# A change to a kernel

A Trainium2 kernel in Tile for eight cores. Each change is traced through the code before it is run; then its result is given, and at the end why.

## The inputs

From the reference program:

~~~python
kernel_name = 'mk_seq_postln_d1_jaxref_r8_c03fac'
~~~

The reference program's inputs, by name, type and shape, before any split over the cores:

~~~text
L0_attn_x: bfloat16 [1, 2048, 128]
L0_attn_Wq: bfloat16 [128, 128]
L0_attn_Wk: bfloat16 [128, 128]
L0_attn_Wv: bfloat16 [128, 256]
L0_attn_Wg: bfloat16 [128, 256]
L0_attn_Wgk1: bfloat16 [128, 16]
L0_attn_Wgk2: bfloat16 [16, 128]
L0_attn_bgk2: bfloat16 [128]
L0_attn_Wo: bfloat16 [256, 128]
L0_attn_g_norm_weight: bfloat16 [64]
L0_ffn_Wr: bfloat16 [128, 8]
L0_ffn_br: bfloat16 [8]
L0_ffn_W1: bfloat16 [8, 128, 512]
L0_ffn_b1: bfloat16 [8, 512]
L0_ffn_W2: bfloat16 [8, 512, 128]
L0_ffn_b2: bfloat16 [8, 128]
~~~

## The kernel

This version passes the check below. Lines that stand in the diff are not repeated here, as marked.

~~~python
import concourse.bass as bass
from concourse import mybir
from concourse.masks import make_identity
ACT = mybir.ActivationFunctionType
OP = mybir.AluOpType
BF = mybir.dt.bfloat16
F32 = mybir.dt.float32
U16 = mybir.dt.uint16
ET = mybir.EngineType
def input_shard_spec():
    return {"L0_attn_x": (None, ("core_a", "core_b", "hbm"), None)}
def kernel(tc, ins, outs):
    nc = tc.nc
    PE, DV, SC, GP, SY = nc.tensor, nc.vector, nc.scalar, nc.gpsimd, nc.sync
# ... lines 15 to 21 stand in the diff
            return psp.tile(shape, dt, name=name, tag="ps")
        SC.preload_act_table_set("natural_log_exp_and_others")
        xn = T([128, 2, 128], BF, "xn")
        SY.dma_start(out=xn[:], in_=x[0].rearrange("(p t) d -> p t d", t=2))
        wg1 = T([128, 16], BF, "wg1")
        SC.dma_start(out=wg1[:], in_=ins["L0_attn_Wgk1"][:, :])
        wg2 = T([17, 128], BF, "wg2")
        SY.dma_start(out=wg2[0:16, :], in_=ins["L0_attn_Wgk2"][:, :])
        SC.dma_start(out=wg2[16:17, :], in_=ins["L0_attn_bgk2"][:].unsqueeze(0))
        wkv = T([128, 384], BF, "wkv")
        SY.dma_start(out=wkv[:, 0:128], in_=ins["L0_attn_Wk"][:, :])
        SY.dma_start(out=wkv[:, 128:384], in_=ins["L0_attn_Wv"][:, :])
        wq = T([128, 128], BF, "wq")
        SY.dma_start(out=wq[:], in_=ins["L0_attn_Wq"][:, :])
        wg = T([128, 256], BF, "wg")
        SY.dma_start(out=wg[:], in_=ins["L0_attn_Wg"][:, :])
        wo = T([128, 2, 128], BF, "wo")
        SY.dma_start(out=wo[:], in_=ins["L0_attn_Wo"].rearrange("(j p) d -> p j d", p=128))
        w1 = T([128, 8, 512], BF, "w1")
        w2 = T([128, 8, 4, 128], BF, "w2")
        w1d = ins["L0_ffn_W1"].rearrange("e d h -> d e h")
        w2d = ins["L0_ffn_W2"].rearrange("e (p c) d -> p e c d", c=4)
        SY.dma_start(out=w1[:, 0:4], in_=w1d[:, 0:4])
        gw = T([128, 1], BF, "gw")
        for j in range(2):
            SY.dma_start(out=gw[64 * j:64 * j + 64, :], in_=ins["L0_attn_g_norm_weight"][:].unsqueeze(1))
        wr = T([128, 8], BF, "wr")
        SY.dma_start(out=wr[:], in_=ins["L0_ffn_Wr"][:, :])
        br = T([128, 8], BF, "br")
        SY.dma_start(out=br[:], in_=ins["L0_ffn_br"][:].unsqueeze(0).broadcast_to([128, 8]))
        b1 = T([128, 8, 4], BF, "b1")
        SY.dma_start(out=b1[:], in_=ins["L0_ffn_b1"].rearrange("e (p c) -> p e c", c=4))
        b2 = T([8, 128], BF, "b2")
        SY.dma_start(out=b2[:], in_=ins["L0_ffn_b2"][:, :])
        late = [SY.dma_start(out=w2[:, 0:4], in_=w2d[:, 0:4]),
                SY.dma_start(out=w1[:, 4:8], in_=w1d[:, 4:8]),
# ... lines 58 to 273 stand in the diff
            rl = [T([128, 256], F32, f"rl{t}") for t in range(2)]
            rs = [T([128, 2, 128], BF, f"rs{t}") for t in range(2)]
# ... lines 276 to 282 stand in the diff
            x1b = T([128, 2, 128], BF, "x1b")
            x1lt = T([128, 2, 128], BF, "x1lt")
# ... lines 285 to 317 stand in the diff
            mx = T([128, 2, 8], F32, "mx")
            ix = T([128, 2, 8], mybir.dt.uint32, "ix")
            ixf = T([128, 2, 2], F32, "ixf")
            ww = T([128, 2, 2], F32, "ww")
            ed = T([128, 2], F32, "ed")
            we = T([128, 2, 8], F32, "we")
            wt2 = T([128, 2, 8], F32, "wt2")
            web = T([128, 2, 8], BF, "web")
            wtb = T([8, 2, 128], BF, "wtb")
            acc = T([128, 2, 128], F32, "acc")
# ... lines 328 to 334 stand in the diff
                    for k2 in range(2):
# ... lines 336 to 342 stand in the diff
            def ffn2(e):
                py[e] = PS([128, 2, 128], name="py")
                for t in range(2):
                    for c in range(4):
                        PE.matmul(py[e][:, t, :], lhsT=hb[e][:, c, 128 * t:128 * t + 128], rhs=w2[:, e, c, :], start=(c == 0), stop=(c == 3))
            def comb(e):
                for t in range(2):
                    DV.scalar_tensor_tensor(acc[:, t, :], py[e][:, t, :], we[:, t, e:e + 1], acc[:, t, :], OP.mult, OP.add)
            def router_scores():
                psc[0] = PS([128, 2, 8], name="psc")
                for t in range(2):
                    PE.transpose(px1[t][:, 1, :], x1l[:, t, :], idb[:])
                    SC.copy(x1lt[:, t, :], px1[t][:, 1, :])
                for t in range(2):
                    PE.matmul(psc[0][:, t, :], lhsT=x1b[:, t, :], rhs=wr[:], start=True, stop=False)
                    PE.matmul(psc[0][:, t, :], lhsT=x1lt[:, t, :], rhs=wr[:], start=False, stop=True)
            def router_pick():
                DV.tensor_tensor(scr[:], psc[0][:], br[:].unsqueeze(1).broadcast_to([128, 2, 8]), OP.add)
                for t in range(2):
                    DV.max(mx[:, t, :], scr[:, t, :])
                    DV.max_index(ix[:, t, :], mx[:, t, :], scr[:, t, :])
                DV.tensor_tensor(ed[:], mx[:, :, 1], mx[:, :, 0], OP.subtract)
                SC.activation(ed[:], ed[:], ACT.Exp)
                DV.tensor_copy(ixf[:], ix[:, :, 0:2])
# ... lines 367 to 375 stand in the diff
                pwt = PS([8, 2, 128], BF, name="pwt")
                for t in range(2):
                    PE.transpose(pwt[:, t, :], web[:, t, :], idb[:])
                DV.tensor_copy(wtb[:], pwt[:])
                pb2 = PS([128, 2, 128], name="pb2")
# ... lines 381 to 416 stand in the diff
~~~

## The check

Each version is built for the chip and then run in the instruction-level simulator with its race detector on. The run must end, and the outputs must be finite and agree with the reference within bounds. A version can fail by a data race, a semaphore race, a deadlock, NaN or inf, wrong values, a read of memory that it has not written, or a refusal by the build. The simulator fills memory that was never written with NaN and refuses most reads of bytes that still belong to an earlier tile. Tile gives a tile its slot at its first write; tiles of one tag take their slots in the order in which the code first writes them, while other ready work may be reordered; a deadlock over slots is found when the kernel is built.

## Change 1, to the kernel above

~~~diff
--- before.py
+++ after.py
@@ -15,7 +15,7 @@
     x, out = ins["L0_attn_x"], outs[0]
     def sync_dep(frm, to, why):
         tc.add_manual_dep(frm.ins, to.ins.name, mybir.DependencyInfo(mybir.DependencyClass.Sync, mybir.DependencyReason.DATA), reason=why)
-    with tc.sbuf_pool(name="sb", bufs=1) as sb, tc.sbuf_pool(name="wk", bufs=4) as wk, tc.psum_pool(name="ps", bufs=8) as psp:
+    with tc.sbuf_pool(name="sb", bufs=1) as sb, tc.sbuf_pool(name="wk", bufs=4) as wk, tc.psum_pool(name="psd", bufs=1) as psd, tc.psum_pool(name="ps", bufs=7) as psp:
         def T(shape, dt, name):
             return sb.tile(shape, dt, name=name)
         def PS(shape, dt=F32, name="p"):
@@ -58,216 +58,243 @@
                 SY.dma_start(out=w2[:, 4:8], in_=w2d[:, 4:8])]
         idb = T([128, 128], BF, "idb")
         make_identity(nc, idb[:])
+        def tril(shape, op, val, name, base=0, cm=1, pat=None, dt=BF):
+            m = T(shape, dt, name)
+            GP.memset(m[:], val)
+            GP.affine_select(out=m[:], in_=m[:], pattern=pat, compare_op=op, fill=0.0, base=base, channel_multiplier=cm)
+            return m
+        U = tril([128, 128], OP.is_ge, 1.0, "U", cm=-1, pat=[[1, 128]])
         r1 = T([17, 256], BF, "r1")
         GP.memset(r1[:], 1.0)
-        U = T([128, 128], BF, "U")
-        GP.memset(U[:], 1.0)
-        GP.affine_select(out=U[:], in_=U[:], pattern=[[1, 128]], compare_op=OP.is_ge, fill=0.0, base=0, channel_multiplier=-1)
-        lst = T([128, 128], BF, "lst")
-        GP.memset(lst[:], 1.0)
-        GP.affine_select(out=lst[:], in_=lst[:], pattern=[[-1, 128]], compare_op=OP.is_gt, fill=0.0, base=0, channel_multiplier=1)
+        nlst = tril([128, 128], OP.is_gt, -1.0, "nlst", pat=[[-1, 128]])
+        nones = T([128, 128], BF, "nones")
+        GP.memset(nones[:], -1.0)
+        lst = tril([128, 128], OP.is_gt, 1.0, "lst", pat=[[-1, 128]])
         ones = T([128, 128], BF, "ones")
         GP.memset(ones[:], 1.0)
-        bo = T([128, 128], BF, "bo")
-        GP.memset(bo[:], 0.0)
-        GP.memset(bo[0:64, 0:64], 1.0 / 64)
-        GP.memset(bo[64:128, 64:128], 1.0 / 64)
-        cm = T([128, 8, 4, 16], BF, "cm")
-        GP.memset(cm[:], 1.0)
-        GP.affine_select(out=cm[:], in_=cm[:], pattern=[[16, 8], [0, 4], [1, 16]], compare_op=OP.is_ge, fill=0.0, base=0, channel_multiplier=-1)
         hm = T([128, 4, 64], BF, "hm")
         GP.memset(hm[:], 0.0)
         for h in range(4):
             GP.memset(hm[32 * h:32 * h + 32, h, :], 1.0)
-        at = T([128, 2, 8, 4, 16], BF, "at")
-        GP.memset(at[:], 0.0)
-        zz = T([1, 512], BF, "zz")
-        GP.memset(zz[:], 0.0)
-        eps = T([128, 1], F32, "eps")
-        GP.memset(eps[:], 1e-5)
-        io8 = T([128, 8], F32, "io8")
-        GP.iota(io8[:], pattern=[[1, 8]], base=0, channel_multiplier=0, allow_small_or_imprecise_dtypes=True)
+        cm = tril([128, 8, 4, 16], OP.is_ge, 1.0, "cm", cm=-1, pat=[[16, 8], [0, 4], [1, 16]])
+        at = [T([128, 8, 4, 16], BF, f"at{t}") for t in range(2)]
+        for t in range(2):
+            GP.memset(at[t][:], 0.0)
         one1 = T([1, 128], F32, "one1")
         GP.memset(one1[:], 1.0)
         big = T([1, 16], F32, "big")
         GP.memset(big[:, 0:8], 0.0)
         GP.memset(big[:, 8:16], 1.0e6)
-        lt8 = T([8, 8], F32, "lt8")
-        GP.memset(lt8[:], 1.0)
-        GP.affine_select(out=lt8[:], in_=lt8[:], pattern=[[-1, 8]], compare_op=OP.is_gt, fill=0.0, base=0, channel_multiplier=1)
-        st8 = T([8, 8], F32, "st8")
-        GP.memset(st8[:], 1.0)
-        GP.affine_select(out=st8[:], in_=st8[:], pattern=[[1, 8]], compare_op=OP.is_gt, fill=0.0, base=0, channel_multiplier=-1)
+        lt8 = tril([8, 8], OP.is_gt, 1.0, "lt8", pat=[[-1, 8]], dt=F32)
+        st8 = tril([8, 8], OP.is_gt, 1.0, "st8", cm=-1, pat=[[1, 8]], dt=F32)
+        eps = T([128, 1], F32, "eps")
+        GP.memset(eps[:], 1e-5)
+        f40 = T([128, 1], F32, "f40")
+        GP.memset(f40[:], 40.0)
+        bo = T([128, 128], BF, "bo")
+        GP.memset(bo[:], 0.0)
+        GP.memset(bo[0:64, 0:64], 1.0 / 64)
+        GP.memset(bo[64:128, 64:128], 1.0 / 64)
+        io8 = T([128, 8], F32, "io8")
+        GP.iota(io8[:], pattern=[[1, 8]], base=0, channel_multiplier=0, allow_small_or_imprecise_dtypes=True)
         wos = T([128, 2, 128], BF, "wos")
         GP.tensor_scalar(wos[:], wo[:], gw[:], None, OP.mult)
         MA = T([128, 512], BF, "MA")
         MB = T([128, 4, 128], BF, "MB")
         MAk = MA[:, 0:256].rearrange("p (i j) -> p i j", i=4)
+        zd = T([128, 512], BF, "zd")
+        pdum = psd.tile([128, 512], F32, name="pdum")
         msgt = T([1, 128], F32, "msgt")
         msg = T([128, 64], BF, "msg")
         evt = T([8, 128], F32, "evt")
         every = T([128, 8, 64], BF, "every")
+        def warm(*ns):
+            for n in ns:
+                PE.matmul(pdum[:, 0:n], lhsT=zd[:, 0:128], rhs=zd[:, 0:n], start=True, stop=True)
+        def exp16(o, i):
+            SC.activation(o, i, ACT.Exp, scale=-1.0 / 16)
         with tc.manual_schedule(engines={ET.PE, ET.Activation, ET.DVE}):
+            DV.memset(zd[:], 0.0)
             DV.memset(MA[:, 0:256], 0.0)
             DV.memset(MB[:], 0.0)
+            warm(512, 512, 512, 256)
             px = [PS([128, 128], BF, name=f"px{t}") for t in range(2)]
             for t in range(2):
                 PE.transpose(px[t][:], xn[:, t, :], idb[:])
+            warm(128, 128, 128)
             xt = T([128, 128, 2], BF, "xt")
             xtf = xt[:].rearrange("d p t -> d (p t)")
             DV.tensor_copy(xt[:, :, 0], px[0][:])
             SC.copy(xt[:, :, 1], px[1][:])
-            pr = PS([16, 256])
-            PE.matmul(pr[:], lhsT=wg1[:], rhs=xtf, start=True, stop=True)
-            DV.tensor_copy(r1[0:16, 0:128], pr[:, 0:128])
-            SC.copy(r1[0:16, 128:256], pr[:, 128:256])
-            pz = PS([128, 2, 128])
+            pr = [PS([16, 128], name=f"pr{b}") for b in range(2)]
+            for b in range(2):
+                PE.matmul(pr[b][:], lhsT=wg1[:], rhs=xtf[:, 128 * b:128 * b + 128], start=True, stop=True)
+            warm(128, 128)
+            DV.tensor_copy(r1[0:16, 0:128], pr[0][:])
+            SC.copy(r1[0:16, 128:256], pr[1][:])
+            pz = PS([128, 2, 128], name="pz")
             for b in range(2):
                 PE.matmul(pz[:, b, :], lhsT=r1[:, 128 * b:128 * b + 128], rhs=wg2[:], start=True, stop=True)
-            za = T([128, 256], F32, "za")
-            zm = T([128, 256], F32, "zm")
-            pzf = pz[:].rearrange("p a b -> p (a b)")
-            SC.activation(za[:], pzf, ACT.Abs)
-            DV.tensor_scalar(zm[:], pzf, -160.0, 0.0, OP.max, OP.min)
-            SC.activation(za[:], za[:], ACT.Exp, scale=-1.0)
-            SC.activation(za[:], za[:], ACT.Ln, bias=1.0)
-            pkv = []
-            kv = T([128, 2, 384], BF, "kv")
-            for b in range(2):
-                p = PS([128, 384], name=f"pkv{b}")
-                PE.matmul(p[:], lhsT=xtf[:, 128 * b:128 * b + 128], rhs=wkv[:], start=True, stop=True)
-                pkv.append(p)
-            pqk = PS([128, 2, 256])
-            PE.matmul(pqk[:, 0, :], lhsT=wq[:], rhs=xtf, start=True, stop=True)
-            PE.matmul(pqk[:, 1, :], lhsT=wkv[:, 0:128], rhs=xtf, start=True, stop=True)
-            DV.tensor_copy(kv[:, 0, :], pkv[0][:])
             for i in range(4):
                 n = 16 * (i + 1)
                 DV.tensor_tensor(MAk[:, i, 0:n], U[:, 16 * i + 7:16 * i + 8].broadcast_to([128, n]), U[:, 0:n], OP.subtract)
+            za = T([128, 2, 128], F32, "za")
+            zab = T([128, 2, 128], BF, "zab")
+            zm = T([128, 2, 128], BF, "zm")
+            SC.activation(za[:], pz[:], ACT.Abs)
+            SC.activation(za[:], za[:], ACT.Exp, scale=-1.0)
+            SC.activation(zab[:], za[:], ACT.Ln, bias=1.0)
+            DV.tensor_scalar(zm[:], pz[:], -160.0, 0.0, OP.max, OP.min)
+            pkv = [PS([128, 384], name=f"pkv{b}") for b in range(2)]
+            kv = T([128, 2, 384], BF, "kv")
+            for b in range(2):
+                PE.matmul(pkv[b][:], lhsT=xtf[:, 128 * b:128 * b + 128], rhs=wkv[:], start=True, stop=True)
+            DV.tensor_copy(kv[:, 0, :], pkv[0][:])
+            pq, pk = PS([128, 256], name="pq"), PS([128, 256], name="pk")
+            PE.matmul(pk[:], lhsT=wkv[:, 0:128], rhs=xtf, start=True, stop=True)
+            PE.matmul(pq[:], lhsT=wq[:], rhs=xtf, start=True, stop=True)
+            prv = PS([128, 3, 128], name="prv")
+            def sums(src, l, o, first):
+                kw = dict(start=first, stop=not first, skip_group_check=True)
+                PE.matmul(prv[:, 0, :], lhsT=l[:], rhs=src[:, 0, :], **kw)
+                PE.matmul(prv[:, 1, :], lhsT=l[:], rhs=src[:, 1, :], **kw)
+                PE.matmul(prv[:, 2, :], lhsT=l[:], rhs=src[:, 0, :], **kw)
+                PE.matmul(prv[:, 0, :], lhsT=o[:], rhs=src[:, 1, :], start=False, stop=not first, skip_group_check=True)
+            sums(zm, nlst, nones, True)
+            sums(zab, lst, ones, False)
             sp = T([128, 2, 128], BF, "sp")
-            DV.tensor_tensor(sp[:].rearrange("p a b -> p (a b)"), za[:], zm[:], OP.subtract)
-            prv = PS([128, 384])
-            PE.matmul(prv[:, 0:128], lhsT=lst[:], rhs=sp[:, 0, :], start=True, stop=False)
-            PE.matmul(prv[:, 0:128], lhsT=ones[:], rhs=sp[:, 1, :], start=False, stop=True)
-            PE.matmul(prv[:, 128:256], lhsT=lst[:], rhs=sp[:, 1, :], start=True, stop=True)
-            PE.matmul(prv[:, 256:384], lhsT=lst[:], rhs=sp[:, 0, :], start=True, stop=True)
-            ptot = PS([1, 128])
+            DV.tensor_tensor(sp[:], zab[:], zm[:], OP.subtract)
+            SC.copy(kv[:, 1, :], pkv[1][:])
+            ptot = PS([1, 128], name="ptot")
             for b in range(2):
                 PE.matmul(ptot[:], lhsT=ones[:, 0:1], rhs=sp[:, b, :], start=(b == 0), stop=(b == 1))
             erv = T([128, 3, 128], BF, "erv")
-            ervf = erv[:].rearrange("p a b -> p (a b)")
-            SC.activation(ervf[:, 0:256], prv[:, 0:256], ACT.Exp, scale=-1.0 / 16)
-            SC.activation(ervf[:, 256:384], prv[:, 256:384], ACT.Exp, scale=-1.0 / 16)
+            exp16(erv[:, 0:2, :], prv[:, 0:2, :])
+            kr = T([128, 3, 128], BF, "kr")
+            kt = T([128, 256], BF, "kt")
+            DV.tensor_copy(kt[:], pk[:])
             DV.tensor_copy(msgt[:], ptot[:])
-            DV.tensor_copy(kv[:, 1, :], pkv[1][:])
-            kr = T([128, 3, 128], BF, "kr")
             DV.tensor_tensor(kr[:, 0:2, :], erv[:, 0:2, :], kv[:, :, 0:128], OP.mult)
-            pS = PS([128, 2, 64])
+            exp16(erv[:, 2, :], prv[:, 2, :])
+            def mm_M(t, part):
+                p = PS([128, 512], name=f"pM{t}{part}")
+                PE.matmul(p[:], lhsT=sp[:, t, :], rhs=(MB[:].rearrange("p a b -> p (a b)") if part else MA[:]), start=True, stop=True)
+                return p
+            for i in range(4):
+                n = 16 * (i + 5)
+                DV.tensor_tensor(MB[:, i, 0:n], U[:, 16 * i + 71:16 * i + 72].broadcast_to([128, n]), U[:, 0:n], OP.subtract)
+            pS = PS([128, 64], name="pS")
             for b in range(2):
                 for h in range(4):
-                    PE.matmul(pS[32 * h:32 * h + 32, 0, :], lhsT=kr[:, b, 32 * h:32 * h + 32], rhs=kv[:, b, 128 + 64 * h:192 + 64 * h],
+                    PE.matmul(pS[32 * h:32 * h + 32, :], lhsT=kr[:, b, 32 * h:32 * h + 32], rhs=kv[:, b, 128 + 64 * h:192 + 64 * h],
                               start=(b == 0), stop=(b == 1), tile_position=(0, 32 * h))
-            DV.tensor_copy(msg[:], pS[:, 0, :])
+            DV.tensor_copy(msg[:], pS[:])
             with tc.collective(replica_groups=[list(range(8))], shared_outs=[evt[:], every[:]], sems=2) as cc:
                 s0, s1 = cc.sems
                 inc0 = cc.remote_dma_broadcast_einops(evt[:], msgt[:], remote_sem=s0, repeat="R p f -> S (R p) f")
                 inc1 = cc.remote_dma_broadcast_einops(every[:], msg[:], remote_sem=s1, repeat="R p f -> S p R f")
                 cc.wait_inc(s0, inc0, acquire=[evt[:]])
                 cc.wait_inc(s1, inc1, acquire=[every[:]])
-            pid = DV.partition_id()
-            tri = T([8, 8], F32, "tri")
-            DV.tensor_tensor(tri[:], lt8[:], st8[:, bass.ds(pid, 1)].broadcast_to([8, 8]), OP.mult)
-            bigr = T([1, 8], F32, "bigr")
-            DV.tensor_copy(bigr[:], big[:, bass.ds(8 - pid, 8)])
-            for i in range(4):
-                n = 16 * (i + 5)
-                DV.tensor_tensor(MB[:, i, 0:n], U[:, 16 * i + 71:16 * i + 72].broadcast_to([128, n]), U[:, 0:n], OP.subtract)
-            DV.tensor_tensor(MA[:, 256:384].rearrange("p (i j) -> p i j", i=8), U[:].rearrange("p (i j) -> p i j", i=8),
-                             U[:, 7::16].unsqueeze(2).broadcast_to([128, 8, 16]), OP.subtract)
-            DV.tensor_copy(MA[:, 384:512], U[:])
-            DV.tensor_tensor(kr[:, 2, :], erv[:, 2, :], kv[:, 0, 0:128], OP.mult)
             SCL = 32.0 ** -0.5
             qs = T([128, 256], BF, "qs")
-            DV.tensor_scalar(qs[:], pqk[:, 0, :], SCL, None, OP.mult)
-            kt = T([128, 256], BF, "kt")
-            DV.tensor_copy(kt[:], pqk[:, 1, :])
-            for h in range(4):
-                PE.matmul(pS[32 * h:32 * h + 32, 1, :], lhsT=kr[:, 2, 32 * h:32 * h + 32], rhs=kv[:, 0, 128 + 64 * h:192 + 64 * h],
-                          start=True, stop=True, tile_position=(0, 32 * h))
-            pMA, pMB = [], []
-            for t in range(2):
-                pa_, pb_ = PS([128, 512], name=f"pMA{t}"), PS([128, 512], name=f"pMB{t}")
-                PE.matmul(pa_[:], lhsT=sp[:, t, :], rhs=MA[:], start=True, stop=True)
-                PE.matmul(pb_[:], lhsT=sp[:, t, :], rhs=MB[:].rearrange("p a b -> p (a b)"), start=True, stop=True)
-                pMA.append(pa_)
-                pMB.append(pb_)
-            stb = T([128, 4, 64], BF, "stb")
-            DV.tensor_tensor(stb[:], pS[:, 1, :].unsqueeze(1).broadcast_to([128, 4, 64]), hm[:], OP.mult)
             eA = [T([128, 512], BF, f"eA{t}") for t in range(2)]
             eB = [T([128, 4, 128], BF, f"eB{t}") for t in range(2)]
+            qh = [T([128, 8, 16], BF, f"qh{t}") for t in range(2)]
             qbd = [T([128, 8, 4, 16], BF, f"qbd{t}") for t in range(2)]
             khe = [T([128, 4, 64], BF, f"khe{t}") for t in range(2)]
             kho = [T([128, 4, 128], BF, f"kho{t}") for t in range(2)]
+            stb = T([128, 4, 64], BF, "stb")
             qi = T([128, 256], BF, "qi")
-            qc1 = T([128, 128], BF, "qc1")
-            pat = [None, None]
-            po = PS([128, 2, 256], name="po")
-            for t in range(2):
-                SC.activation(eA[t][:], pMA[t][:], ACT.Exp, scale=-1.0 / 16)
-                SC.activation(eB[t][:].rearrange("p a b -> p (a b)"), pMB[t][:], ACT.Exp, scale=-1.0 / 16)
+            qc = T([128, 256], BF, "qc")
+            po = [PS([128, 2, 128], name=f"po{t}") for t in range(2)]
+            def ex(t, p0, p1):
+                exp16(eA[t][:], p0[:])
+                exp16(eB[t][:].rearrange("p a b -> p (a b)"), p1[:])
+            def qk(t):
                 tk = slice(128 * t, 128 * t + 128)
-                qh = T([128, 8, 16], BF, f"qh{t}")
-                DV.tensor_tensor(qh[:].rearrange("p a b -> p (a b)"), qs[:, tk], eA[t][:, 256:384], OP.mult)
-                DV.tensor_tensor(qbd[t][:], qh[:].unsqueeze(2).broadcast_to([128, 8, 4, 16]), hm[:, :, 0:16].unsqueeze(1).broadcast_to([128, 8, 4, 16]), OP.mult)
+                DV.tensor_tensor(qh[t][:].rearrange("p a b -> p (a b)"), qs[:, tk], eA[t][:, 256:384], OP.mult)
+                DV.tensor_tensor(qbd[t][:], qh[t][:].unsqueeze(2).broadcast_to([128, 8, 4, 16]), hm[:, :, 0:16].unsqueeze(1).broadcast_to([128, 8, 4, 16]), OP.mult)
                 DV.tensor_tensor(khe[t][:], eA[t][:, 0:256].rearrange("p (i j) -> p i j", i=4), kt[:, 128 * t:128 * t + 64].unsqueeze(1).broadcast_to([128, 4, 64]), OP.mult)
                 DV.tensor_tensor(kho[t][:], eB[t][:], kt[:, tk].unsqueeze(1).broadcast_to([128, 4, 128]), OP.mult)
-                DV.tensor_tensor(qi[:, tk], qs[:, tk], eA[t][:, 384:512], OP.mult)
-                pat[t] = PS([128, 8, 4, 16], name=f"pat{t}")
+            def scores(t):
+                pe_, po_ = PS([64, 4, 4, 16], name=f"pate{t}"), PS([128, 4, 4, 16], name=f"pato{t}")
                 for i in range(4):
-                    PE.matmul(pat[t][0:64, i], lhsT=khe[t][:, i, :], rhs=qbd[t][:, i], start=True, stop=True)
+                    PE.matmul(pe_[:, i], lhsT=khe[t][:, i, :], rhs=qbd[t][:, i], start=True, stop=True)
                 for i in range(4):
-                    PE.matmul(pat[t][:, 4 + i], lhsT=kho[t][:, i, :], rhs=qbd[t][:, 4 + i], start=True, stop=True)
-                if t == 0:
-                    PE.matmul(po[:].rearrange("p a b -> p (a b)"), lhsT=zz[:, 0:128], rhs=zz[:], start=True, stop=True)
-                DV.copy_predicated(at[0:64, t, 0:4], cm[0:64, 0:4].bitcast(U16), pat[t][0:64, 0:4])
-                DV.copy_predicated(at[:, t, 4:8], cm[:, 4:8].bitcast(U16), pat[t][:, 4:8])
-                for h in range(4):
-                    h0 = 64 * (h % 2)
-                    PE.matmul(po[h0:h0 + 64, h // 2, tk], lhsT=kv[:, t, 128 + 64 * h:192 + 64 * h], rhs=at[:, t, :, h, :], start=False, stop=True, skip_group_check=True)
-            DV.tensor_scalar(qc1[:], qi[:, 128:256], eA[0][:, 511:512], None, OP.mult)
+                    PE.matmul(po_[:, i], lhsT=kho[t][:, i, :], rhs=qbd[t][:, 4 + i], start=True, stop=True)
+                return pe_, po_
+            def mask(t, pats):
+                DV.copy_predicated(at[t][0:64, 0:4], cm[0:64, 0:4].bitcast(U16), pats[0][:])
+                DV.copy_predicated(at[t][:, 4:8], cm[:, 4:8].bitcast(U16), pats[1][:])
+            def intra(b):
+                for t in range(2):
+                    for h in range(4):
+                        h0 = 64 * (h % 2)
+                        PE.matmul(po[t][h0:h0 + 64, h // 2, 64 * b:64 * b + 64], lhsT=kv[:, b, 128 + 64 * h:192 + 64 * h],
+                                  rhs=at[b][:, :, h, t::2], start=True, stop=False, skip_group_check=True)
+            pg = [PS([128, 256], name=f"pg{j}") for j in range(2)]
+            sg = [T([128, 256], F32, f"sg{j}") for j in range(2)]
+            gt = T([128, 2, 256], BF, "gt")
+            pM00 = mm_M(0, 0)
+            DV.tensor_scalar(qs[:], pq[:], SCL, None, OP.mult)
+            pM01 = mm_M(0, 1)
+            ex(0, pM00, pM01)
+            DV.tensor_tensor(kr[:, 2, :], erv[:, 2, :], kv[:, 0, 0:128], OP.mult)
+            qk(0)
+            pM10 = mm_M(1, 0)
+            pM11 = mm_M(1, 1)
+            ex(1, pM10, pM11)
+            pP = PS([128, 64], name="pP")
+            for h in range(4):
+                PE.matmul(pP[32 * h:32 * h + 32, :], lhsT=kr[:, 2, 32 * h:32 * h + 32], rhs=kv[:, 0, 128 + 64 * h:192 + 64 * h],
+                          start=True, stop=True, tile_position=(0, 32 * h))
+            pats0 = scores(0)
             for j in range(2):
-                PE.matmul(po[:, j, 128:256], lhsT=stb[:, 2 * j:2 * j + 2, :].rearrange("p a b -> p (a b)"), rhs=qi[:, 128:256], start=False, stop=True, skip_group_check=True)
-            pw = PS([128, 8])
+                PE.matmul(pg[j][:], lhsT=wg[:, 128 * j:128 * j + 128], rhs=xtf, start=True, stop=True)
+            pid = DV.partition_id()
+            tri = T([8, 8], F32, "tri")
+            bigr = T([1, 8], F32, "bigr")
+            DV.tensor_tensor(tri[:], lt8[:], st8[:, bass.ds(pid, 1)].broadcast_to([8, 8]), OP.mult)
+            DV.tensor_copy(bigr[:], big[:, bass.ds(8 - pid, 8)])
+            pw = PS([128, 8], name="pw")
             PE.matmul(pw[:], lhsT=one1[:], rhs=bigr[:], start=True, stop=False)
             PE.matmul(pw[:], lhsT=evt[:], rhs=tri[:], start=False, stop=True)
             ws = T([128, 8], BF, "ws")
-            SC.activation(ws[:], pw[:], ACT.Exp, scale=-1.0 / 16)
+            exp16(ws[:], pw[:])
             dg = T([128, 8, 128], BF, "dg")
-            DV.tensor_tensor(dg[:], idb[:].unsqueeze(1).broadcast_to([128, 8, 128]), ws[:].unsqueeze(2).broadcast_to([128, 8, 128]), OP.mult)
-            pg = PS([128, 512], name="pg")
+            GP.affine_select(out=dg[:], in_=ws[:].unsqueeze(2).broadcast_to([128, 8, 128]), pattern=[[0, 8], [-1, 128]], compare_op=OP.is_equal, fill=0.0, base=0, channel_multiplier=1)
             for j in range(2):
-                PE.matmul(pg[:, 256 * j:256 * j + 256], lhsT=wg[:, 128 * j:128 * j + 128], rhs=xtf, start=True, stop=True)
-            sg = T([128, 512], F32, "sg")
-            sgm = T([128, 512], F32, "sgm")
-            DV.tensor_scalar(sgm[:], pg[:], -40.0, None, OP.max)
-            SC.activation(sg[:], sgm[:], ACT.Exp, scale=-1.0)
-            SC.activation(sg[:], sg[:], ACT.Ln, bias=1.0)
-            sgb = T([128, 512], BF, "sgb")
-            SC.activation(sgb[:], sg[:], ACT.Exp, scale=-1.0)
-            gt = T([128, 512], BF, "gt")
-            DV.tensor_tensor(gt[:], sgb[:], pg[:], OP.mult)
-            psi = PS([128, 64])
+                SC.activation(sg[j][:], pg[j][:], ACT.Relu, bias=f40[:])
+                SC.activation(sg[j][:], sg[j][:], ACT.Exp, scale=-1.0, bias=f40[:])
+                SC.activation(sg[j][:], sg[j][:], ACT.Ln, bias=1.0)
+                SC.activation(gt[:, j, :], sg[j][:], ACT.Exp, scale=-1.0)
+            DV.tensor_tensor(stb[:], pP[:].unsqueeze(1).broadcast_to([128, 4, 64]), hm[:], OP.mult)
+            DV.tensor_tensor(qi[:, 0:128], qs[:, 0:128], eA[0][:, 384:512], OP.mult)
+            mask(0, pats0)
+            intra(0)
+            qk(1)
+            DV.tensor_tensor(qi[:, 128:256], qs[:, 128:256], eA[1][:, 384:512], OP.mult)
+            pats1 = scores(1)
+            mask(1, pats1)
+            intra(1)
+            DV.tensor_copy(qc[:, 0:128], qi[:, 0:128])
+            DV.tensor_scalar(qc[:, 128:256], qi[:, 128:256], eA[0][:, 511:512], None, OP.mult)
+            for t in range(2):
+                for j in range(2):
+                    PE.matmul(po[t][:, j, 64:128], lhsT=stb[:, 2 * j:2 * j + 2, :].rearrange("p a b -> p (a b)"), rhs=qi[:, 128 + t::2], start=False, stop=False, skip_group_check=True)
+            for j in range(2):
+                DV.tensor_tensor(gt[:, j, :], gt[:, j, :], pg[j][:], OP.mult)
+            psi = PS([128, 64], name="psi")
             for s in range(8):
                 PE.matmul(psi[:], lhsT=dg[:, s, :], rhs=every[:, s, :], start=(s == 0), stop=(s == 7))
             sin = T([128, 4, 64], BF, "sin")
             got = DV.tensor_tensor(sin[:], psi[:].unsqueeze(1).broadcast_to([128, 4, 64]), hm[:], OP.mult)
-            for j in range(2):
-                PE.matmul(po[:, j, 0:128], lhsT=sin[:, 2 * j:2 * j + 2, :].rearrange("p a b -> p (a b)"), rhs=qi[:, 0:128], start=False, stop=True, skip_group_check=True)
-                PE.matmul(po[:, j, 128:256], lhsT=sin[:, 2 * j:2 * j + 2, :].rearrange("p a b -> p (a b)"), rhs=qc1[:], start=False, stop=True, skip_group_check=True)
+            for t in range(2):
+                for j in range(2):
+                    PE.matmul(po[t][:, j, :], lhsT=sin[:, 2 * j:2 * j + 2, :].rearrange("p a b -> p (a b)"), rhs=qc[:, t::2], start=False, stop=True, skip_group_check=True)
             for d in late:
                 sync_dep(d, got, "weights behind the state exchange")
-            pot = po[:].rearrange("p j (n t) -> p t j n", t=2)
-            gtt = gt[:].rearrange("p (j n t) -> p t j n", j=2, t=2)
+            gtt = gt[:].rearrange("p j (n t) -> p t j n", t=2)
             sq = [T([128, 2, 128], BF, f"sq{t}") for t in range(2)]
             og = [T([128, 2, 128], BF, f"og{t}") for t in range(2)]
             of = [T([128, 2, 128], BF, f"of{t}") for t in range(2)]
@@ -276,7 +303,6 @@
             pms = [PS([128, 256], name=f"pms{t}") for t in range(2)]
             pa = [PS([128, 128], name=f"pa{t}") for t in range(2)]
             px1 = [PS([128, 2, 128], BF, name=f"px1{t}") for t in range(2)]
-            y1 = T([128, 2, 128], F32, "y1")
             x1 = T([128, 2, 128], F32, "x1")
             x1n = T([128, 2, 128], BF, "x1n")
             x1l = T([128, 2, 128], BF, "x1l")
@@ -285,33 +311,36 @@
             st6 = T([128, 2, 6], F32, "st6")
             mv = T([128, 2, 2], F32, "mv")
             rr = T([128, 2], F32, "rr")
-            SC.activation(sq[0][:], pot[:, 0], ACT.Square)
-            DV.tensor_tensor(og[0][:], gtt[:, 0], pot[:, 0], OP.mult)
-            SC.activation(sq[1][:], pot[:, 1], ACT.Square)
-            DV.tensor_tensor(og[1][:], gtt[:, 1], pot[:, 1], OP.mult)
+            SC.activation(sq[0][:], po[0][:], ACT.Square)
+            SC.activation(sq[1][:], po[1][:], ACT.Square)
+            DV.tensor_tensor(og[0][:], gtt[:, 0], po[0][:], OP.mult)
+            DV.tensor_tensor(og[1][:], gtt[:, 1], po[1][:], OP.mult)
             for t in range(2):
                 PE.matmul(pms[t][:], lhsT=bo[:], rhs=sq[t][:].rearrange("p a b -> p (a b)"), start=True, stop=True)
+                PE.matmul(pa[t][:], lhsT=idb[:], rhs=xn[:, t, :], start=True, stop=False)
+            warm(256, 256)
             for t in range(2):
                 SC.activation(rl[t][:], pms[t][:], ACT.Ln, bias=eps[:])
                 SC.activation(rs[t][:].rearrange("p a b -> p (a b)"), rl[t][:], ACT.Exp, scale=-0.5)
                 DV.tensor_tensor(of[t][:], og[t][:], rs[t][:], OP.mult)
                 for j in range(2):
-                    PE.matmul(pa[t][:], lhsT=of[t][:, j, :], rhs=wos[:, j, :], start=(j == 0), stop=(j == 1))
-            for t in range(2):
-                DV.tensor_tensor(y1[:, t, :], pa[t][:], xn[:, t, :], OP.add)
-                DV.bn_stats(st6[:, t, :], y1[:, t, :])
+                    PE.matmul(pa[t][:], lhsT=of[t][:, j, :], rhs=wos[:, j, :], start=False, stop=(j == 1))
+                warm(256, 256)
+                DV.bn_stats(st6[:, t, :], pa[t][:])
                 DV.bn_aggr(mv[:, t, :], st6[:, t, :])
+            for t in range(2):
                 SC.activation(rr[:, t:t + 1], mv[:, t, 1:2], ACT.Ln, bias=eps[:])
                 SC.activation(rr[:, t:t + 1], rr[:, t:t + 1], ACT.Exp, scale=-0.5)
             for t in range(2):
-                DV.tensor_scalar(x1n[:, t, :], y1[:, t, :], mv[:, t, 0:1], rr[:, t:t + 1], OP.subtract, OP.mult)
+                DV.tensor_scalar(x1n[:, t, :], pa[t][:], mv[:, t, 0:1], rr[:, t:t + 1], OP.subtract, OP.mult)
                 PE.transpose(px1[t][:, 0, :], x1n[:, t, :], idb[:])
                 if t == 0:
                     SC.copy(x1b[:, t, :], px1[t][:, 0, :])
                 else:
                     DV.tensor_copy(x1b[:, t, :], px1[t][:, 0, :])
-            for t in range(2):
-                DV.tensor_scalar(x1[:, t, :], y1[:, t, :], mv[:, t, 0:1], rr[:, t:t + 1], OP.subtract, OP.mult)
+            warm(256, 256)
+            for t in range(2):
+                DV.tensor_scalar(x1[:, t, :], pa[t][:], mv[:, t, 0:1], rr[:, t:t + 1], OP.subtract, OP.mult)
                 GP.tensor_tensor(x1l[:, t, :], x1[:, t, :], x1n[:, t, :], OP.subtract)
             x1bf = x1b[:].rearrange("p a b -> p (a b)")
             scr = T([128, 2, 8], F32, "scr")
@@ -328,7 +357,7 @@
             hb = [None] * 8
             py = [None] * 8
             psc = [None]
-            def ffn1(e, split):
+            def ffn1(e, dve=()):
                 hb[e] = wk.tile([128, 4, 256], BF, name="hb")
                 for c2 in range(2):
                     ph = PS([128, 2, 256], name="ph")
@@ -336,7 +365,7 @@
                         PE.matmul(ph[:, k2, :], lhsT=w1[:, e, 2 * c2 + k2::4], rhs=x1bf, start=True, stop=True)
                     for k2 in range(2):
                         c = 2 * c2 + k2
-                        if c in split:
+                        if c2 in dve:
                             DV.tensor_scalar(hb[e][:, c, :], ph[:, k2, :], b1[:, e, c:c + 1], 0.0, OP.add, OP.max)
                         else:
                             SC.activation(hb[e][:, c, :], ph[:, k2, :], ACT.Relu, bias=b1[:, e, c:c + 1])
@@ -367,9 +396,9 @@
                 DV.tensor_scalar(ww[:, :, 0], ed[:], 1.0, None, OP.add)
                 DV.reciprocal(ww[:, :, 0], ww[:, :, 0])
                 DV.tensor_tensor(ww[:, :, 1], ed[:], ww[:, :, 0], OP.mult)
-                for t in range(2):
-                    DV.tensor_scalar(we[:, t, :], io8[:], ixf[:, t, 0:1], ww[:, t, 0:1], OP.is_equal, OP.mult)
-                    DV.tensor_scalar(wt2[:, t, :], io8[:], ixf[:, t, 1:2], ww[:, t, 1:2], OP.is_equal, OP.mult)
+                for k, w_ in ((0, we), (1, wt2)):
+                    DV.tensor_tensor(w_[:], io8[:].unsqueeze(1).broadcast_to([128, 2, 8]), ixf[:, :, k:k + 1].broadcast_to([128, 2, 8]), OP.is_equal)
+                    DV.tensor_tensor(w_[:], w_[:], ww[:, :, k:k + 1].broadcast_to([128, 2, 8]), OP.mult)
                 DV.tensor_tensor(we[:], we[:], wt2[:], OP.add)
                 DV.tensor_copy(web[:], we[:])
             def bias2():
@@ -381,36 +410,39 @@
                 for t in range(2):
                     PE.matmul(pb2[:, t, :], lhsT=wtb[:, t, :], rhs=b2[:], start=True, stop=True)
                 DV.tensor_tensor(acc[:], x1[:], pb2[:], OP.add)
-            ffn1(0, (2,))
-            ffn1(1, ())
+            fin = T([128, 256], BF, "fin")
+            st62 = T([128, 2, 6], F32, "st62")
+            mv2 = T([128, 2, 2], F32, "mv2")
+            rr2 = T([128, 2], F32, "rr2")
+            ffn1(0)
+            ffn1(1)
             router_scores()
             router_pick()
             ffn2(0)
-            ffn1(2, (2,))
+            ffn1(2)
             bias2()
             ffn2(1)
             comb(0)
             for e in range(3, 8):
-                ffn1(e, (2, ) if e % 2 else (1, 3))
+                ffn1(e, (1,))
                 ffn2(e - 1)
                 comb(e - 2)
+            ffn2(7)
             comb(6)
-            ffn2(7)
-            comb(7)
-            fin = T([128, 2, 128], BF, "fin")
-            st62 = T([128, 2, 6], F32, "st62")
-            mv2 = T([128, 2, 2], F32, "mv2")
-            rr2 = T([128, 2], F32, "rr2")
-            for t in range(2):
+            for t in range(2):
+                DV.scalar_tensor_tensor(acc[:, t, :], py[7][:, t, :], we[:, t, 7:8], acc[:, t, :], OP.mult, OP.add)
                 DV.bn_stats(st62[:, t, :], acc[:, t, :])
+            for t in range(2):
                 DV.bn_aggr(mv2[:, t, :], st62[:, t, :])
-                SC.activation(rr2[:, t:t + 1], mv2[:, t, 1:2], ACT.Ln, bias=eps[:])
-                SC.activation(rr2[:, t:t + 1], rr2[:, t:t + 1], ACT.Exp, scale=-0.5)
-            for t in range(2):
-                DV.tensor_scalar(fin[:, t, :], acc[:, t, :], mv2[:, t, 0:1], rr2[:, t:t + 1], OP.subtract, OP.mult)
-        ev = T([128, 8, 256], BF, "ev")
-        with tc.collective(replica_groups=[list(range(8))], shared_outs=[ev[:]], sems=1) as cc:
-            (recv,) = cc.sems
-            inc = cc.remote_dma_broadcast_einops(ev[:], fin[:].rearrange("p t d -> p (t d)"), remote_sem=recv, repeat="R p f -> S p R f")
-            cc.wait_inc(recv, inc, acquire=[ev[:]])
-        SY.dma_start(out=out[0].rearrange("(r p t) d -> p r (t d)", r=8, p=128), in_=ev[:])
+            SC.activation(rr2[:], mv2[:, :, 1], ACT.Ln, bias=eps[:])
+            SC.activation(rr2[:], rr2[:], ACT.Exp, scale=-0.5)
+            for t in range(2):
+                DV.tensor_scalar(fin[:, 128 * t:128 * t + 128], acc[:, t, :], mv2[:, t, 0:1], rr2[:, t:t + 1], OP.subtract, OP.mult)
+        ev = [T([128, 1024], BF, f"ev{i}") for i in range(2)]
+        with tc.collective(replica_groups=[list(range(8))], shared_outs=[ev[0][:], ev[1][:]], sems=2) as cc:
+            for i in range(2):
+                inc = cc.remote_dma_broadcast_einops(ev[i][:], fin[64 * i:64 * i + 64, :], remote_sem=cc.sems[i], repeat="R (a b) f -> S (R a) (b f)", sizes={"b": 4})
+                cc.wait_inc(cc.sems[i], inc, acquire=[ev[i][:]])
+        od = out[0].rearrange("(r i a b t) d -> i r a (b t d)", r=8, i=2, a=16, b=4)
+        for i in range(2):
+            SY.dma_start(out=od[i], in_=ev[i][:].rearrange("(r a) f -> r a f", r=8))
~~~

### Trace

1. The diff in order.
 - Pools: `psp` goes from 8 banks to 7; `psd` gets one bank for `pdum`.
 - Constants: `tril` helper, new `nlst`, `nones`, `f40`; `at` is split in two; `zz` goes.
 - Front end: `warm` matmuls; `pr`, `pq`/`pk` get separate banks; `prv` is fed by `sums` from `zm` and `zab`.
 - Middle: `po` becomes two tiles; `qk`, `scores`, `mask`, `intra` replace the loop; the zero matmul into `po` goes; `dg` moves to `GP.affine_select`; the gate uses Relu with bias.
 - Norm: `y1` goes, with the residual added on PE through `idb` into `pa`.
 - FFN: `ffn1(e, dve)` splits by `c2`; router weights use broadcast operands.
 - Tail: `fin` is flat; two broadcasts go into `ev[0]`, `ev[1]`; two output DMAs.

2. Slots. Can seven "ps" banks close a cycle? In write order: px0, px1, pr0, pr1, pz, pkv0, pkv1, pk, pq, prv, ptot, pS, pM00, pM01, pM10, pM11, pP, pate0, pato0, pg0, pg1, pw, po0, po1, pate1, pato1, psi. Tile 8 (pk) can take px0, read by the `xt` copies. Tile 16 (pM11) can take pq, read by `qs` after pM00. Tile 22 (pw) needs ptot or pM00, both read earlier on DVE and ACT. po0 and po1 follow pM11 and pP, whose readers `ex(1)` and `stb` do not need po. psi follows pg0, read by the gate multiply that precedes it. pms0, pa0, pms1, pa1 follow pg1, pw, po0, po1, all read before `of`. py0 follows px1[0], read in `router_scores`. Every holder's last reader stands earlier, so no cycle.

3. `pdum`. Columns 0:512 in fp32 are 2048 bytes, one bank of its own. `DV.memset(zd[:], 0.0)` precedes the first `warm`, and nobody reads `pdum`. PE is the sole writer. Closed.

4. `nlst` keeps -1.0 where p - j > 0, the same triangle as `lst`, so `lst·(zab - zm)` equals `lst·zab + nlst·zm`. The algebra of `sums` is right if PSUM adds.

5. Does PSUM add there? `prv` is `[128, 3, 128]` fp32, 1536 bytes, so regions 0, 1 and 2 share one bank. The Trainium skill's PSUM page states that a matmul with the first flag clears the written bits of the whole 2 KiB bank on the quadrants it writes, data kept, and that a later matmul without it overwrites where the bit is clear. All of these outputs cover 128 partitions. Trace `sums(zm, nlst, nones, True)`:
 - Region 0, `start=True`: bits of columns 0:128 set, data nlst·zm0.
 - Region 1, `start=True`: all bits clear, then 128:256 set.
 - Region 2, `start=True`: all bits clear, then 256:384 set.
 - Region 0 again, `start=False`, `nones`·zm1: bits clear, so it overwrites, and nlst·zm0 is lost.

 Then `sums(zab, lst, ones, False)`:
 - Region 0 adds lst·zab0, bit set.
 - Region 1: bit clear, so lst·zab1 overwrites nlst·zm1.
 - Region 2 adds correctly.
 - Region 0 adds ones·zab1.

 Region 0 lacks the zm0 term and region 1 lacks the zm1 term. `skip_group_check=True` turns off a check, not the bits. The removed code finished region 0's two matmuls before starting region 1, so it did not lose them.

6. Size of that loss. `zm` holds min(z, 0) clamped at -160; for every negative z the softplus of -z is dominated by it. `exp16(erv[:, 0:2, :], prv[:, 0:2, :])` scales `kr`, hence `pS`, `msg` and the state sent to every core. The values stay finite, since the remaining terms are non-negative and the exponent is non-positive.

7. Does `po` suffer too? `po[t]` is `[128, 2, 128]` fp32, 1024 bytes, one bank. `intra(0)` for t: h=0 writes partitions 0:64, columns of j=0, `start=True`; h=1 partitions 64:128, j=0; h=2 partitions 0:64, j=1, `start=True`, clearing the j=0 bits on quadrants 0 and 1; h=3 does likewise on quadrants 2 and 3. `intra(1)` writes columns 64:128 the same way. At its end only j=1, columns 64:128 has bits set.
 - The `stb` matmul on j=0, columns 64:128, `start=False`, overwrites the second block's intra-chunk part for j=0; for j=1 it adds.
 - The `sin` matmul on `po[t][:, 0, :]`: columns 0:64 clear, overwritten; 64:128 add.
 - For j=1: columns 0:64 clear, overwritten; 64:128 add.

 Three quarters of the intra-chunk attention vanish. The old code had one full-width zero matmul with `zz` and then only `start=False`, which kept all bits set; that line is the one removed.

8. Other shared banks. `pS` and `pP` write one quadrant per h, so a start clears only its own quadrant. `pa[t]` opens with `idb`·xn, `stop=False`; the `warm` matmuls in between go to `pdum`'s bank, so the residual survives, and `pa` gets both `wos` products. `pz` and the score tiles have one matmul per region, with nothing to add.

9. `dg`: `GP.affine_select` reads `ws` and writes `dg`, both SBUF; the condition p - j == 0 gives the diagonal. `ws` is written by `exp16(ws[:], pw[:])` just before. Gate: Relu(x+40), then exp(40 - relu), Ln(1+·), exp(-·): a sigmoid with x clamped at -40, at most e^40, finite in fp32.

10. Tail. In a rank, row 128i + 8a + 2b + t equals 2p + t with p = 64i + 4a + b, so `od` matches "(R a) (b f)". The einops source steps partitions in b, and `ev` viewed as "(r a) f -> r a f" steps partitions in a second dim. The Trainium skill's DMA page warns that DMAs take partitions from the first dim alone; r and a form one uniform run of 128 here, but whether the builder merges them, or how the broadcast lowers its source, is not printed. This remains open and is not needed for the finding.

11. Weighing. No slot cycle, unwritten read or unordered access emerged. The written-bit loss in `prv` and then in `po` follows from PE's program order, is the same on every schedule, and raises no error by itself. The forecast is that the run ends with finite outputs that miss the reference, because attention terms are overwritten.

Verdict before the run: it gives wrong values (chance of passing: 12 in 100).

### Result

The version read memory that it had not written, or went out of bounds.

~~~text
concourse.bass_interp.WorkerFailure: Worker process crashed during simulation: 1 (exit code 1), 2 (exit code 1), 3 (exit code 1), 4 (exit code 1), 5 (exit code 1), 6 (exit code 1), 7 (exit code 1), 8 (exit code 1)
Worker 1 raised RuntimeError: Attempt to read data for sbuf tensor MA_196 (id: 40) accessed memory that's partially uninitialized
(The other workers' errors are in this exception's `raised`, and on stderr.)
~~~

## Trying a fix

The message says that worker 1 read the SBUF tensor `MA_196`, id 40, while part of it was unwritten; all eight workers stopped. `MA` is `[128, 512]`. In the failing version `DV.memset(MA[:, 0:256], 0.0)` and the writes through `MAk` cover columns 0:256 only. `mm_M(0, 0)` then passes `rhs=MA[:]`, all 512 columns, so 256 columns are unwritten. The change removed `DV.tensor_tensor(MA[:, 256:384]...` and `DV.tensor_copy(MA[:, 384:512], U[:])` without moving them, as it moved the `MB` loop. `eA[t][:, 256:384]` and `eA[t][:, 384:512]` still need those coefficients, so zeros would not do. The repair supplies both writes on DVE beside the `MB` loop, ahead of `mm_M(0, 0)`. `MB`, `zd` and both `at` tiles are fully set by memsets before use.

~~~diff
--- before.py
+++ after.py
@@ -184,4 +184,7 @@
                 n = 16 * (i + 5)
                 DV.tensor_tensor(MB[:, i, 0:n], U[:, 16 * i + 71:16 * i + 72].broadcast_to([128, n]), U[:, 0:n], OP.subtract)
+            DV.tensor_tensor(MA[:, 256:384].rearrange("p (i j) -> p i j", i=8), U[:].rearrange("p (i j) -> p i j", i=8),
+                             U[:, 7::16].unsqueeze(2).broadcast_to([128, 8, 16]), OP.subtract)
+            DV.tensor_copy(MA[:, 384:512], U[:])
             pS = PS([128, 64], name="pS")
             for b in range(2):
~~~

The two restored writes fill columns 256:512 with the values that `qh`, `qi` and `eA[0][:, 511:512]` expect, before PE reads `MA`, so the named read is closed. They add no tile and wait on nothing but `U`. The main risk is a second fault behind this one: the starts in `prv` and `po` that clear a shared bank's written bits, found in steps 5 and 7. If the check models that clearing, wrong values follow. Chance of passing: 50 in 100.

The patched version read memory that it had not written, or went out of bounds.

~~~text
concourse.bass_interp.WorkerFailure: Worker process crashed during simulation: 1 (exit code 1), 2 (exit code 1), 3 (exit code 1), 4 (exit code 1), 5 (exit code 1), 6 (exit code 1), 7 (exit code 1), 8 (exit code 1)
Worker 1 raised ValueError: ev0_742: access pattern [[16384, 8], [1, 16384]] at element offset 0, with 2-byte elements, spans bytes [0, 32768) of each partition, counted from the tensor's first byte there, but the tensor's bytes there are [0, 2048). On trn2 a run past the end does not wrap into the next partition: it lands on whatever is allocated after the tensor in the same one. Keep the access inside the tensor, or allocate one tensor that covers the whole range
(The other workers' errors are in this exception's `raised`, and on stderr.)
~~~

### A second try, on top of the first

The run shows the `MA` fault gone; another that it hid now stands. The message names `ev0_742`: `[[16384, 8], [1, 16384]]` at 2 bytes spans 32768 bytes per partition, against the tensor's 2048. Rearranging `ev[i]` to "r a f" gives step 16 * 1024 = 16384, count 8; `a` and `f` merge into 16 * 1024 elements, which step partitions after dim 0. The change's last output line set it off. A repair needs partitions in dim 0 alone: one DMA per rank, 16 rows each, keeps the halves and their layout. The `fin` source also splits partitions, but its broadcast preceded this read without complaint. The written-bit losses of steps 5 and 7 need mending too: one zero matmul per bank, then only `start=False`, as the removed `zz` line did.

~~~diff
--- before.py
+++ after.py
@@ -156,9 +156,10 @@
             prv = PS([128, 3, 128], name="prv")
             def sums(src, l, o, first):
-                kw = dict(start=first, stop=not first, skip_group_check=True)
+                kw = dict(start=False, stop=not first, skip_group_check=True)
                 PE.matmul(prv[:, 0, :], lhsT=l[:], rhs=src[:, 0, :], **kw)
                 PE.matmul(prv[:, 1, :], lhsT=l[:], rhs=src[:, 1, :], **kw)
                 PE.matmul(prv[:, 2, :], lhsT=l[:], rhs=src[:, 0, :], **kw)
                 PE.matmul(prv[:, 0, :], lhsT=o[:], rhs=src[:, 1, :], start=False, stop=not first, skip_group_check=True)
+            PE.matmul(prv[:].rearrange("p a b -> p (a b)"), lhsT=zd[:, 0:128], rhs=zd[:, 0:384], start=True, stop=True)
             sums(zm, nlst, nones, True)
             sums(zab, lst, ones, False)
@@ -232,8 +233,10 @@
             def intra(b):
                 for t in range(2):
+                    if b == 0:
+                        PE.matmul(po[t][:].rearrange("p a b -> p (a b)"), lhsT=zd[:, 0:128], rhs=zd[:, 0:256], start=True, stop=True)
                     for h in range(4):
                         h0 = 64 * (h % 2)
                         PE.matmul(po[t][h0:h0 + 64, h // 2, 64 * b:64 * b + 64], lhsT=kv[:, b, 128 + 64 * h:192 + 64 * h],
-                                  rhs=at[b][:, :, h, t::2], start=True, stop=False, skip_group_check=True)
+                                  rhs=at[b][:, :, h, t::2], start=False, stop=False, skip_group_check=True)
             pg = [PS([128, 256], name=f"pg{j}") for j in range(2)]
             sg = [T([128, 256], F32, f"sg{j}") for j in range(2)]
@@ -449,3 +452,4 @@
         od = out[0].rearrange("(r i a b t) d -> i r a (b t d)", r=8, i=2, a=16, b=4)
         for i in range(2):
-            SY.dma_start(out=od[i], in_=ev[i][:].rearrange("(r a) f -> r a f", r=8))
+            for r in range(8):
+                SY.dma_start(out=od[i, r], in_=ev[i][16 * r:16 * r + 16, :])
~~~

Each output DMA now reads 16 partitions by 1024 elements, inside `ev[i]`, and the two halves still cover all 256 rows of each rank. The zero matmuls set every bit of the used columns, so each later product adds, and they leave the order of first writes as it was. No tile is added. The risk left is the lowering of the `fin` source, whose partitions are split in "(a b)", and any numerical difference that the two crashes hid. Chance of passing: 77 in 100.

The patched version passed the check.

The pass confirms the `MA` writes and the per-rank reads of `ev[i]`, which the two messages called for; it was not run on a chip. No run had the rest of the patch without the zero matmuls and the `start=False` edits, so these are not proven needed. The patch cures; it gives up two output DMAs for sixteen and adds three matmuls. No run printed the order behind "its broadcast preceded this read". That split source of `fin` remains, its lowering unprinted.

## Why change 1 failed

A tile's bytes need a writer before most reads, the one of `MA` here included; that rule comes from the check and the first message. Before the change, the two DVE writes of columns 256:384 and 384:512 stood ahead of the matmuls that take `rhs=MA[:]`. The message does not name the reading instruction; it is likely the matmul of `pM00 = mm_M(0, 0)`, the first whole read of `MA`. A chip would be harmed too: by the code those columns would carry whatever SBUF held into the attention queries.

The second fault has its own rule, in the second message and on the Trainium skill's DMA page: an SBUF operand of a DMA takes its partitions from dim 0 alone, and later steps run on inside the same partition. The removed tail kept partitions first, in one `ev` of `[128, 8, 256]` read as `ev[:]`. On a chip, by that rule, each run of 16384 elements would take its first 1024 from the right row of `ev[i]` and the other 15 rows' worth from bytes past the tensor in that partition.

The trace in hindsight. No step visited `MA`. Step 1 lists the middle of the kernel without the two deleted `MA` writes, and step 11 then claims "No slot cycle, unwritten read or unordered access emerged" although no step had matched each removed write to a remaining reader.

Step 10 cited the rule that decides the second fault and pointed at the right view of `ev`, then set it aside as "not needed for the finding". It noted that `r` and `a` form one uniform run of 128; the second message shows that the access pattern did not merge them.

The losses in steps 5 and 7 follow from the written-bit rule of the Trainium skill's PSUM page, but no printed run shows them. Step 6 overstates the size of the first: the softplus of -z is -min(z, 0) plus ln(1 + exp(-|z|)), and for z between about -0.48 and 0 the logarithm is the larger term, so `zm` does not dominate "for every negative z". Both failing runs stopped on a memory error, and the patched version mends `prv` and `po` together with `ev`. The forecast of wrong values was therefore not borne out, and what a chip would give is not run.

Step 2 has a slip that changes nothing: by the rotation of seven that it uses for its other tiles, `pw`, the 22nd, follows the 15th, `pM10`, and not `ptot` or `pM00`. The reader of `pM10`, `ex(1)`, also stands earlier, and the version was built and reached the simulator, so no cycle over slots was found.

To carry over. When a rewrite moves or drops blocks, list every deleted write and look for a remaining writer of exactly those columns before each remaining read of the tile, above all where one operand reads the whole tile and the other writers cover only a slice. Settle an open doubt about a DMA view as well: if a later dim steps partitions, write out the steps and compare the span with the tensor's row.
